# A change to a kernel

A Trainium2 kernel in Tile. Each change is traced through the code before it is run; then its result is given, and at the end why.

## The inputs

The reference program's inputs, by name, type and shape:

~~~text
x: float32 [12500, 256]
src: int32 [200000]
dst: int32 [200000]
L0_gnn_W_pre: float32 [256, 256]
L0_gnn_b_pre: float32 [256]
L0_gnn_W1: float32 [256, 256]
L0_gnn_b1: float32 [256]
L0_gnn_W2: float32 [256, 256]
L0_gnn_b2: float32 [256]
L0_gnn_W_post: float32 [256, 256]
L0_gnn_b_post: float32 [256]
L1_gnn_weight: float32 [256, 256]
L1_gnn_attn_l: float32 [4, 64]
L1_gnn_attn_r: float32 [4, 64]
~~~

## The kernel

This version passes the check below. Parts that the changes do not touch are left out, as marked.

~~~python
from contextlib import ExitStack
import concourse.bass as bass
import concourse.tile as tile
from concourse import mybir
from concourse._compat import with_exitstack
from concourse.masks import make_identity
F32 = mybir.dt.float32
BF16 = mybir.dt.bfloat16
I32 = mybir.dt.int32
AF = mybir.ActivationFunctionType
ALU = mybir.AluOpType
AX = mybir.AxisListType
PSUM = bass.MemoryType.PSUM
DRAM = bass.MemoryType.DRAM
P = 128
# ... lines 16 to 18 left out
def general_path(
# ... lines 20 to 24 left out
    w_pre: bass.AP,
    b_pre: bass.AP,
    w1: bass.AP,
    b1: bass.AP,
# ... lines 29 to 36 left out
):
    nc = tc.nc
    N, D = x.shape
    (E,) = src.shape
    H, C = attn_l.shape
    KC = D // P
    WT = 2
    WN = WT * P
    NW = -(-N // WN)
    NT = NW * WT
    ET = -(-E // P)
    EG = -(-ET // P)
    U = -(-E // (NW * P)) + 2
    assert EG * P >= ET + U and N <= E and D == H * C
    DA = D + 2 * H
    const = ctx.enter_context(tc.tile_pool(name="const", bufs=1))
    work = ctx.enter_context(tc.tile_pool(name="work", bufs=2))
    psum = ctx.enter_context(tc.tile_pool(name="psum", bufs=2, space=PSUM))
    dram = ctx.enter_context(tc.tile_pool(name="dram", bufs=1, space=DRAM))
# ... lines 56 to 58 left out
    ident = const.tile([P, P], F32, name="ident")
    make_identity(nc, ident)
    iota_n = const.tile([P, WN], F32, name="iota_n")
    nc.gpsimd.iota(iota_n, pattern=[[1, WN]], base=0, channel_multiplier=0,
# ... lines 63 to 69 left out
    dinv = const.tile([P, NT], F32, name="dinv")
# ... lines 71 to 80 left out
    with tc.tile_pool(name="prep", bufs=1) as prep:
# ... lines 82 to 98 left out
        wp = load_w(w_pre, "wp")
        bp = const.tile([P, KC], F32, name="bp")
        nc.scalar.dma_start(bp, b_pre.rearrange("(k p) -> p k", p=P))
        wa = load_w(w1, "wa")
# ... lines 103 to 105 left out
        nc.scalar.activation(src_f, src_r, AF.Copy)
        for g0 in range(0, EG, 4):
            g1 = min(g0 + 4, EG)
            for f, t in ((dst_f, dst_t), (src_f, src_t)):
                pt = psum.tile([P, 4, P], F32, name="pt")
                for g in range(g0, g1):
                    nc.tensor.transpose(pt[:, g - g0, :], f[:, g, :], ident)
                nc.vector.tensor_copy(t[:, g0 * P:g1 * P],
                                      pt[:, :g1 - g0, :].rearrange("p a b -> p (a b)"))
        nc.vector.tensor_copy(dst_i, dst_t[:, :NT])
        nc.vector.tensor_scalar(al_i, src_t[:, :NT], float(DA // H), float(D // H),
                                op0=ALU.mult, op1=ALU.add)
# ... lines 118 to 120 left out
        nc.vector.scalar_tensor_tensor(real, dst_f, float(NOWHERE), dst_f,
                                       op0=ALU.is_lt, op1=ALU.mult)
# ... lines 123 to 125 left out
        nc.gpsimd.iota(lo, pattern=[[0, EG], [WN, NW]], base=0, channel_multiplier=0,
                       allow_small_or_imprecise_dtypes=True)
        number = prep.tile([P, EG, NW], F32, name="number")
        nc.gpsimd.iota(number, pattern=[[P, EG], [0, NW]], base=0, channel_multiplier=1,
                       allow_small_or_imprecise_dtypes=True)
        may = prep.tile([P, EG, NW], F32, name="may")
        nc.vector.tensor_tensor(may, t_max[:, :, None].to_broadcast([P, EG, NW]), lo, ALU.is_ge)
        nc.vector.tensor_scalar(lo, lo, float(WN - 1), None, op0=ALU.add)
        below = prep.tile([P, EG, NW], F32, name="below")
        nc.vector.tensor_tensor(below, t_min[:, :, None].to_broadcast([P, EG, NW]), lo, ALU.is_le)
        nc.vector.tensor_mul(may, may, below)
        ends = prep.tile([P, EG, NW], F32, name="ends")
        nc.vector.scalar_tensor_tensor(ends, number, 1.0, may, op0=ALU.add, op1=ALU.mult)
        nc.vector.scalar_tensor_tensor(number, number, -float(NOWHERE), may,
                                       op0=ALU.add, op1=ALU.mult)
        both = prep.tile([P, 2, NW], F32, name="both")
        nc.vector.tensor_reduce(both[:, 0, :], number.rearrange("p g w -> p w g"), AX.X, ALU.min)
        nc.vector.tensor_reduce(both[:, 1, :], ends.rearrange("p g w -> p w g"), AX.X, ALU.max)
        col = prep.tile([NW, 2], F32, name="col")
        for i, op in ((0, ALU.min), (1, ALU.max)):
            pb = psum.tile([NW, P], F32, name="pt")
            nc.tensor.transpose(pb, both[:, i, :], ident)
# ... lines 148 to 150 left out
        for i in range(2):
            pc = psum.tile([1, NW], F32, name="pm")
            nc.tensor.transpose(pc, col[:, i:i + 1], ident[:NW, :NW])
            nc.vector.tensor_copy(bounds[:, i, :], pc)
    with tc.tile_pool(name="deg", bufs=1) as deg:
# ... lines 156 to 169 left out
        for t0 in range(0, ET, B):
# ... lines 171 to 173 left out
            for v, hot, m in ((place, hot_p, P), (tile_of, hot_t, NT)):
                nc.vector.tensor_tensor(hot[:, :n, :],
                                        v[:, t0:t0 + n, None].to_broadcast([P, n, m]),
                                        iota_b[:, None, :m].to_broadcast([P, n, m]), ALU.is_equal)
# ... lines 178 to 182 left out
        nc.vector.reciprocal(dinv, root)
    def load_x(w, name):
        t = work.tile([P, WT, D], F32, name=name, bufs=3)
        n0, n1 = w * WN, min((w + 1) * WN, N)
        k, r = divmod(n1 - n0, P)
        if k < WT:
            nc.vector.memset(t[:, k:, :], 0.0)
        if k:
            nc.sync.dma_start(t[:, :k, :],
                              x[n0:n0 + k * P, :].rearrange("(c p) d -> p c d", p=P))
        if r:
            nc.sync.dma_start(t[:r, k, :], x[n0 + k * P:n1, :])
        return t
    def normed(v):
        stats = work.tile([P, WT, 6], F32, name="stats")
        mv = work.tile([P, WT, 2], F32, name="mv")
        for c in range(WT):
            nc.vector.bn_stats(stats[:, c, :], v[:, c, :])
            nc.vector.bn_aggr(mv[:, c, :], stats[:, c, :])
        dev = work.tile([P, WT], F32, name="dev")
        nc.scalar.activation(dev, mv[:, :, 1], AF.Sqrt, bias=eps)
        nc.vector.reciprocal(dev, dev)
        h = work.tile([P, WT, D], F32, name="h")
        for c in range(WT):
            nc.vector.tensor_scalar(h[:, c, :], v[:, c, :], mv[:, c, 0:1], dev[:, c:c + 1],
                                    op0=ALU.subtract, op1=ALU.mult)
        return h
    def relu_turned(h):
        pt = psum.tile([P, KC, WT, P], F32, name="pt")
        for k in range(KC):
            for c in range(WT):
                nc.tensor.transpose(pt[:, k, c, :], h[:, c, k * P:(k + 1) * P], ident)
# ... lines 215 to 221 left out
    def to_table(ht, w_sb, w, table):
        for c in range(WT):
# ... lines 224 to 226 left out
            nc.vector.tensor_scalar(rows[:, t, :], po, dinv[:, t:t + 1], None, op0=ALU.mult)
        nc.gpsimd.dma_start(table[w * WN:(w + 1) * WN, :].rearrange("(c p) d -> p c d", p=P),
                            rows[:, w * WT:(w + 1) * WT, :])
    def add_edges(table):
        with tc.tile_pool(name="edges", bufs=2) as ep:
# ... lines 232 to 238 left out
                    to = ep.tile([P, U], F32, name="to")
# ... lines 240 to 258 left out
    def received(w, bias):
        h = work.tile([P, WT, D], F32, name="h")
        for c in range(WT):
            t = w * WT + c
            nc.vector.scalar_tensor_tensor(h[:, c, :], rows[:, t, :], dinv[:, t:t + 1], bias,
                                           op0=ALU.mult, op1=ALU.add)
        return h
    for w in range(NW):
        ht = relu_turned(normed(load_x(w, "xt")))
        pm = psum.tile([P, KC, WN], F32, name="pm")
        for m in range(KC):
            for k in range(KC):
                nc.tensor.matmul(pm[:, m, :], wp[:, k, m * P:(m + 1) * P], ht[:, k, :],
                                 start=(k == 0), stop=(k == KC - 1))
        h1 = work.tile([P, KC, WN], F32, name="h1")
        for m in range(KC):
            nc.scalar.activation(h1[:, m, :], pm[:, m, :], AF.Identity, bias=bp[:, m:m + 1])
        to_table(h1, wa, w, table1)
    wb = load_w(w2, "wb")
    b1r = load_row(b1, "b1r")
# ... lines 279 to 293 left out
    for w in range(NW):
        xb = load_x(w, "xt")
# ... lines 296 to 304 left out
        for c in range(WT):
            pm = psum.tile([P, DA], F32, name="pm")
            times(ht, wg, c, pm)
            nc.scalar.activation(got[:, c, :], pm, AF.Copy)
        nc.sync.dma_start(table3[w * WN:(w + 1) * WN, :].rearrange("(c p) d -> p c d", p=P), got)
    G = 7
    left = table3[:].rearrange("n (a h) -> (n a) h", h=H)
    with tc.tile_pool(name="att", bufs=2) as ap:
        for t0 in range(0, NT, G):
# ... lines 314 to 325 left out
            nc.vector.scalar_tensor_tensor(s[:, :g, :], s[:, :g, :], SLOPE, s[:, :g, :],
                                           op0=ALU.mult, op1=ALU.max)
            m = ap.tile([P, G], F32, name="m")
            nc.vector.tensor_reduce(m[:, :g], s[:, :g, :], AX.X, ALU.max)
            nc.vector.tensor_sub(s[:, :g, :], s[:, :g, :],
                                 m[:, :g, None].to_broadcast([P, g, H]))
# ... lines 332 to 334 left out
            nc.vector.tensor_mul(s[:, :g, :], s[:, :g, :],
                                 m[:, :g, None].to_broadcast([P, g, H]))
            res = ap.tile([P, G, D], F32, name="res", bufs=3)
            for j in range(g):
                part = ap.tile([P, H, C], F32, name="part")
                nc.vector.tensor_mul(part, xa[:, j, :D].rearrange("p (h c) -> p h c", h=H),
                                     s[:, j, :, None].to_broadcast([P, H, C]))
                mix = ap.tile([P, C], F32, name="mix")
                nc.vector.tensor_reduce(mix, part.rearrange("p h c -> p c h"), AX.X, ALU.add)
                nc.vector.tensor_add(res[:, j, :].rearrange("p (h c) -> p h c", h=H),
                                     rows[:, t0 + j, :].rearrange("p (h c) -> p h c", h=H),
                                     mix[:, None, :].to_broadcast([P, H, C]))
# ... lines 347 to 353 left out
def fast_path(
# ... lines 355 to 360 left out
    w_pre: bass.AP,
    b_pre: bass.AP,
    w1: bass.AP,
    b1: bass.AP,
# ... lines 365 to 372 left out
):
    nc = tc.nc
    N, D = x.shape
    (E,) = src.shape
    H, C = attn_l.shape
    KC = D // P
    J = 14
    CE = J * P
    NCH = -(-E // CE)
    NT = -(-N // P)
    assert D == H * C
# ... lines 384 to 389 left out
    D1 = D + 4
    DA = D + 2 * H
    DR = D + H
    G = 7
    NG = NT // G
    assert NG * G == NT
    nj = [min(J, -(-(E - c * CE) // P)) for c in range(NCH)]
    complete = [min(max((M * c - LAG) // P, 0), NT) for c in range(NCH)] + [NT]
    assert NCH <= P and complete[NCH - 1] >= NT - 2
    const = ctx.enter_context(tc.tile_pool(name="fconst", bufs=1))
    dram = ctx.enter_context(tc.tile_pool(name="fdram", bufs=1, space=DRAM))
    table1 = dram.tile([NT * P, D1], F32, name="ftable1")
# ... lines 402 to 405 left out
    assert AC * J == NT and AC * CE <= E and XW < NT
# ... lines 407 to 410 left out
    roots = dram.tile([NT, P], F32, name="roots")
    ident = const.tile([P, P], F32, name="fident")
    make_identity(nc, ident)
    iota_w = const.tile([P, P], F32, name="iota_w")
    nc.gpsimd.iota(iota_w, pattern=[[1, P]], base=0, channel_multiplier=0,
# ... lines 416 to 423 left out
    dinv = const.tile([P, NT], F32, name="fdinv")
    dinv2 = const.tile([P, NT], F32, name="fdinv2")
    root_t = const.tile([NT, P], F32, name="root_t")
# ... lines 427 to 435 left out
    nc.gpsimd.iota(lane, pattern=[[0, 1]], base=0, channel_multiplier=1,
                   allow_small_or_imprecise_dtypes=True)
    wf = const.tile([P, KC, D], F32, name="wf")
    bb = const.tile([2, D], F32, name="bb")
    RAW = 4
    KR = RAW * J
    assert KR <= P and KR * P <= E
    lohi = dram.tile([2, KR, P], BF16, name="lohi")
    ring = ctx.enter_context(ExitStack())
    gp = ring.enter_context(tc.tile_pool(name="fgots", bufs=1))
    d_src = gp.tile([P, KR], F32, name="d_src")
    raw_mv = gp.tile([P, KR, 2], F32, name="raw_mv")
    raw_sc = gp.tile([P, KR], F32, name="raw_sc")
# ... lines 449 to 452 left out
    def new_got():
        return gp.tile([P, J, D1], F32, name="fgot", bufs=RAW + 1)
    raw = [new_got() for c in range(RAW)]
    def raw_stats(c):
# ... lines 457 to 460 left out
        k = slice(c * J, (c + 1) * J)
        nc.scalar.activation(raw_sc[:, k], raw_mv[:, k, 1], AF.Sqrt, bias=eps)
    def raw_ends(c, both):
        lo, hi = both[:, :CE], both[:NT, CE:2 * CE]
        for v, n, i in ((lo, P, 0), (hi, NT, 1)):
            nc.sync.dma_start(v, lohi[i, c * J:(c + 1) * J, :].rearrange(
# ... lines 467 to 470 left out
    def raw_sources(c, ends, m, new_psum):
        lo, hi = ends
        for j0 in range(0, J, 4):
            j1 = min(j0 + 4, J)
            e = slice(j0 * P, j1 * P)
# ... lines 476 to 478 left out
            nc.vector.scalar_tensor_tensor(m[:NT, e], hi[:, e], lane[:NT], pt,
                                           op0=ALU.is_equal, op1=ALU.mult)
# ... lines 481 to 485 left out
    def raw_scaled(c):
        k = slice(c * J, (c + 1) * J)
        nc.vector.reciprocal(raw_sc[:, k], raw_sc[:, k])
        nc.vector.tensor_mul(raw_sc[:, k], raw_sc[:, k], d_src[:, k])
        nc.vector.scalar_tensor_tensor(raw_mv[:, k, 0], raw_mv[:, k, 0], -1.0, raw_sc[:, k],
                                       op0=ALU.mult, op1=ALU.mult)
        nc.vector.tensor_copy(raw[c][:, :, D], d_src[:, k])
        for j in range(J):
            v = raw[c][:, j, :D]
            i = c * J + j
            nc.scalar.activation(v, v, AF.Relu, bias=raw_mv[:, i, 0:1], scale=raw_sc[:, i:i + 1])
    with tc.tile_pool(name="fprep", bufs=1) as prep:
        LB = 16
        R = 2 * LB
        NL = 2 * LAG + P
        L = 7
        c_of = [0, 28, 56, 84, 105, NCH]
        NPT = len(c_of) - 1
        CP = [c_of[k + 1] - c_of[k] for k in range(NPT)]
        Q = [n // L for n in CP]
        I = J * max(Q)
        BLOCK = 4 * max(CP)
        JB = [min(BLOCK // n, J) for n in CP]
        NA = NT * P // LB
        AW = [(n * M + NL) // LB + 2 for n in CP]
        AW = [n + n % 2 for n in AW]
        assert all(n % L == 0 for n in CP) and M % LB == 0 and max(AW) <= 256
        a_of = [max(M * c - LAG, 0) // LB for c in c_of[:-1]]
        w_of = [0] + [((M * c - LAG) // P) // G * G for c in c_of[1:-1]] + [NT]
        last = E - (NCH - 1) * CE
        edges = ExitStack()
        rows_p = edges.enter_context(tc.tile_pool(name="frows", bufs=1))
        def load_edges(e, pad, name):
            t = rows_p.tile([NCH, CE], I32, name=name)
            if last < CE:
                nc.vector.memset(t[:, last:], pad)
            some = (NCH - 1) // 16 * 16
            for c0, c1 in ((0, some), (some, NCH - 1)):
                nc.sync.dma_start(t[c0:c1, :],
                                  e[c0 * CE:c1 * CE].rearrange("(c e) -> c e", e=CE))
            nc.sync.dma_start(t[NCH - 1:NCH, :last], e[None, (NCH - 1) * CE:])
            return t
        early_t = rows_p.tile([KR, 5 * P], F32, name="early")
# ... lines 529 to 548 stand in the diff
            for k in range(fetched, min(fetched + n, KR)):
                c, j = divmod(k, J)
                nc.gpsimd.indirect_dma_start(
# ... lines 552 to 564 stand in the diff
            g = len(xs)
            n0, n1 = g * G * P, min((g + 1) * G * P, N)
# ... lines 567 to 573 stand in the diff
            nc.sync.dma_start(xt[:, :k, :D],
                              x[n0:n0 + k * P, :].rearrange("(c p) d -> p c d", p=P))
            if r:
                nc.sync.dma_start(xt[:r, k, :D], x[n0 + k * P:n1, :])
            xs.append(xt)
        for g in range(XB):
            load_x()
            if g == 1:
                src_r = load_edges(src, 0, "fsrc_r")
        def new_hot_n():
            return prep.tile([I, L * max(AW)], BF16, name="hot_n", bufs=2)
        zeros = new_hot_n()[:1, :512]
        nc.gpsimd.memset(zeros, 0.0)
        slide = prep.tile([P, 2 * I - 1], BF16, name="slide")
        nc.gpsimd.memset(slide, 0.0)
        nc.gpsimd.memset(slide[:, I - 1:I], 1.0)
        iota_r = prep.tile([P, R, BLOCK], BF16, name="iota_r")
        nc.gpsimd.iota(iota_r, pattern=[[1, R], [0, BLOCK]], base=0, channel_multiplier=0,
                       allow_small_or_imprecise_dtypes=True)
        perm = prep.tile([NCH, NPT, max(Q), L], F32, name="perm")
        nc.gpsimd.memset(perm, 0.0)
        for k in range(NPT):
            p = perm[:, k, :Q[k], :]
            nc.gpsimd.affine_select(out=p, in_=p, compare_op=ALU.not_equal, fill=1.0,
                                    base=-c_of[k], pattern=[[-L, Q[k]], [-1, L]],
                                    channel_multiplier=1)
        mean = prep.tile([NCH, 1], F32, name="fmean")
        nc.gpsimd.iota(mean, pattern=[[0, 1]], base=-LAG, channel_multiplier=M,
                       allow_small_or_imprecise_dtypes=True)
        nc.gpsimd.tensor_scalar(mean, mean, 0.0, None, op0=ALU.max)
        mean_i = prep.tile([NCH, 1], I32, name="mean_i")
# ... lines 605 to 617 stand in the diff
        low = prep.tile([NCH, J], F32, name="low")
        nc.vector.tensor_copy(low, low_i)
        near = rows_p.tile([NCH, CE], F32, name="near_f")
        nc.vector.tensor_tensor(near.rearrange("c (j e) -> c j e", e=P),
                                dst_r.rearrange("c (j e) -> c j e", e=P),
                                low[:, :, None].to_broadcast([NCH, J, P]), ALU.subtract)
        by_kq = prep.tile([NCH, NPT, max(Q)], F32, name="by_kq")
        nc.vector.tensor_reduce(by_kq, perm, AX.X, ALU.add)
        by_kl = prep.tile([NCH, NPT, L], F32, name="by_kl")
        nc.vector.tensor_reduce(by_kl, perm.rearrange("c k q l -> c k l q"), AX.X, ALU.add)
        low_q = [prep.tile([NCH, J, q], F32, name=f"low_q{k}") for k, q in enumerate(Q)]
        for k, q in enumerate(Q):
            nc.gpsimd.tensor_mul(low_q[k], low[:, :, None].to_broadcast([NCH, J, q]),
                                 by_kq[:, k, None, :q].to_broadcast([NCH, J, q]))
        iota_a = prep.tile([I, L, max(AW)], BF16, name="iota_a")
        nc.gpsimd.iota(iota_a, pattern=[[0, L], [1, max(AW)]], base=0, channel_multiplier=0,
                       allow_small_or_imprecise_dtypes=True)
        base = prep.tile([NCH, 1], F32, name="base")
        nc.vector.tensor_copy(base, dst_r[:, 0:1])
        nc.vector.tensor_scalar(mean_i, mean_i, ~(P - 1), None, op0=ALU.bitwise_and)
        fetch(2)
# ... lines 639 to 641 left out
        mv = prep.tile([P, NT, 2], F32, name="fmv")
        sc = prep.tile([P, NT], F32, name="fsc")
        nb = prep.tile([P, NT], F32, name="fnb")
        def offsets():
            off = prep.tile([NCH, 1], F32, name="off")
            nc.gpsimd.tensor_copy(off, mean_i)
            nc.gpsimd.tensor_scalar(off, off, float(P * NT), None, op0=ALU.min)
            nc.gpsimd.tensor_sub(off, base, off)
            ok = prep.tile([NCH, 2], F32, name="ok")
            nc.gpsimd.tensor_sub(keeps[:, 1:2], mean, base)
            nc.gpsimd.tensor_scalar(keeps[:, 0:1], keeps[:, 1:2], 0.0, None, op0=ALU.is_le)
            nc.gpsimd.tensor_scalar(keeps[:, 1:2], keeps[:, 1:2], float(NL), float(P), op0=ALU.add,
                                    op1=ALU.min)
            nc.gpsimd.tensor_scalar(ok[:, 0:1], off, 0.0, None, op0=ALU.is_ge)
            nc.gpsimd.tensor_scalar(ok[:, 1:2], off, float(OFF), None, op0=ALU.is_le)
            for i in range(2):
                nc.gpsimd.tensor_mul(keeps[:, 0:1], keeps[:, 0:1], ok[:, i:i + 1])
            nc.gpsimd.tensor_scalar(off, off, 0.0, float(OFF), op0=ALU.max, op1=ALU.min)
            return off
        with tc.tile_pool(name="wpsum", bufs=2, space=PSUM) as psum:
            wpt = prep.tile([P, KC, D], F32, name="wpt")
            for k in range(KC):
                pt = psum.tile([P, D], F32, name="fw")
                for i in range(KC):
                    nc.tensor.transpose(pt[:, i * P:(i + 1) * P], wp[:, i, k * P:(k + 1) * P],
                                        ident)
                nc.scalar.activation(wpt[:, k, :], pt, AF.Copy)
            for i in range(KC):
                pw = psum.tile([P, D], F32, name="fw")
                for k in range(KC):
                    nc.tensor.matmul(pw, wpt[:, k, i * P:(i + 1) * P], wa[:, k, :],
                                     start=(k == 0), stop=(k == KC - 1))
                nc.scalar.activation(wf[:, i, :], pw, AF.Copy)
            pw = psum.tile([P, D], F32, name="fw")
            for k in range(KC):
                nc.tensor.matmul(pw[:1, :], bp[:, k:k + 1], wa[:, k, :], start=(k == 0),
                                 stop=(k == KC - 1))
            nc.scalar.activation(bb[:1, :], pw[:1, :], AF.Copy)
        with tc.tile_pool(name="fpsum", bufs=2, space=PSUM) as psum, \
                tc.tile_pool(name="cpsum", bufs=1, space=PSUM) as cpsum:
            AB = -(-NA // 512)
            count = [cpsum.tile([R, 512], F32, name=f"count{i}") for i in range(AB)]
            for i in range(AB):
                nc.tensor.matmul(count[i], zeros[:, :R], zeros, start=True, stop=False,
                                 skip_group_check=True)
            def turned(rows, t, copy):
                for j0 in range(0, J, 4):
                    n = min(4, J - j0)
                    pt = psum.tile([P, 4, NCH], F32, name="ft")
                    for j in range(j0, j0 + n):
                        nc.tensor.transpose(pt[:, j - j0, :], rows[:, j * P:(j + 1) * P],
                                            ident[:NCH, :NCH])
                    copy(t[:, j0:j0 + n, :], pt[:, :n, :])
            def by_act(o, i):
                nc.scalar.activation(o, i, AF.Copy)
# ... lines 697 to 699 left out
            for k, q in enumerate(Q):
                nc.tensor.matmul(pa[:J * q, k, :], low_q[k].rearrange("c j q -> c (j q)"),
                                 by_kl[:, k, :], start=True, stop=True)
                nc.scalar.activation(a_bf[:J * q, k, :], pa[:J * q, k, :], AF.Copy,
                                     scale=1.0 / LB, bias=-float(a_of[k]))
            def turn_to():
                to_f = dst_r.bitcast(F32)
                nc.vector.tensor_scalar(to_f, dst_r, base, None, op0=ALU.subtract)
                turned(to_f, to_t.rearrange("p c j -> p j c"), by_act)
            def turn_src():
                src_f = src_r.bitcast(F32)
                nc.scalar.activation(src_f, src_r, AF.Copy)
                turned(src_f, src_t.rearrange("p c j -> p j c"), by_act)
            flipped = set()
            def flip(g):
                if g not in flipped:
                    flipped.add(g)
                    nc.vector.reciprocal(sc[:, g * G:(g + 1) * G], sc[:, g * G:(g + 1) * G])
            def stats(g):
                w0 = g * G
                st = prep.tile([P, G, 6], F32, name="fstats", bufs=2)
                for i in range(G):
                    nc.vector.bn_stats(st[:, i, :], xs[g][:, i, :D])
                if g:
                    flip(g - 1)
                for i in range(G):
                    nc.vector.bn_aggr(mv[:, w0 + i, :], st[:, i, :])
                nc.scalar.activation(sc[:, w0:w0 + G], mv[:, w0:w0 + G, 1], AF.Sqrt, bias=eps)
            parts = {}
            def count_block(k, j0):
                m = min(JB[k], J - j0)
                n, q_n, rows = CP[k], Q[k], J * Q[k]
                hot = prep.tile([P, R * BLOCK], BF16, name="hot_r", bufs=2)
                hot = hot[:, :R * m * n].rearrange("p (r j c) -> p r j c", j=m, c=n)
                near = near_t[:, None, j0:j0 + m, c_of[k]:c_of[k + 1]]
                nc.vector.tensor_tensor(
                    hot, near.to_broadcast([P, R, m, n]),
                    iota_r[:, :, :m * n].rearrange("p r (j c) -> p r j c", c=n), ALU.is_equal)
                if j0 == 0:
                    parts[k] = cpsum.tile([I, R, L], F32, name="tiles", bufs=2)[:rows]
                for j in range(m):
                    for q in range(q_n):
                        i = (j0 + j) * q_n + q
                        nc.tensor.matmul(parts[k], slide[:, I - 1 - i:I - 1 - i + rows],
                                         hot[:, :, j, q * L:(q + 1) * L], start=(i == 0),
                                         stop=(i == rows - 1))
            def place(k):
                rows, aw = J * Q[k], AW[k]
                tiles = prep.tile([I, R, L], BF16, name="tiles_b", bufs=2)[:rows]
                nc.scalar.activation(tiles, parts[k], AF.Copy)
                hot = new_hot_n()
                hot = hot[:rows, :L * aw].rearrange("i (l a) -> i l a", a=aw)
                nc.vector.tensor_tensor(hot, a_bf[:rows, k, :, None].to_broadcast([rows, L, aw]),
                                        iota_a[:rows, :, :aw], ALU.is_equal)
                a0, a1 = a_of[k], min(a_of[k] + aw, NA)
                for i in range(a0 // 512, -(-a1 // 512)):
                    b0, b1 = max(a0, i * 512), min(a1, (i + 1) * 512)
                    for l in range(L):
                        nc.tensor.matmul(count[i][:, b0 - i * 512:b1 - i * 512], tiles[:, :, l],
                                         hot[:, l, b0 - a0:b1 - a0], start=False, stop=False,
# ... lines 760 to 769 stand in the diff
                        i, o = divmod(a, 512)
                        m = min(end - a, 512 - o)
                        by_act(cs[r0:r0 + R, a - a0:a - a0 + m], count[i][:, o:o + m])
                        a += m
                parts[k] = psum.tile([P, NT], F32, name="fdegs", bufs=1)
                cq = cs.rearrange("r (w q) -> r q w", q=BQ)
                for q in range(BQ):
                    nc.tensor.matmul(parts[k][:, :nw], sel[:, q, :], cq[:, q, :],
                                     start=(q == 0), stop=(q == BQ - 1))
            def norms(k):
                w0, w1 = w_of[k], w_of[k + 1]
                nc.scalar.activation(deg[:, w0:w1], parts[k][:, :w1 - w0], AF.Copy, bias=1.0)
# ... lines 782 to 803 stand in the diff
                    if both and i % 2:
                        nc.vector.tensor_scalar(h, h, sc[:, w:w + 1], nb[:, w:w + 1],
                                                op0=ALU.mult, op1=ALU.add)
                        nc.vector.tensor_scalar(h, h, 0.0, None, op0=ALU.max)
                    else:
                        nc.scalar.activation(h, h, AF.Relu, bias=nb[:, w:w + 1],
                                             scale=sc[:, w:w + 1])
                nc.sync.dma_start(
                    table1[g * G * P:(g + 1) * G * P, :].rearrange("(c p) d -> p c d", p=P), t)
            blocks = [(k, j0) for k in range(NPT) for j0 in range(0, J, JB[k])]
            stats(0)
            n_stats, due, late = 1, [], None
            def one_more():
                nonlocal n_stats
                if n_stats < len(xs):
                    stats(n_stats)
# ... lines 820 to 833 stand in the diff
                    due.append((s + 2, k - 1 if k and j0 == 0 else k))
# ... lines 835 to 841 stand in the diff
                    turn_src()
                    edges.close()
# ... lines 844 to 852 stand in the diff
            while n_stats < NG or due:
# ... lines 854 to 863 stand in the diff
            nc.vector.tensor_copy(parts_d[:, 1, :], rest)
            nc.vector.tensor_sub(rest, rest, parts_d[:, 1, :])
            nc.vector.tensor_copy(parts_d[:, 2, :], rest)
            raw_hots(lohi_0)
            raw_sources(0, lohi_0, iota_r.rearrange("p r b -> p (r b)").bitcast(F32),
                        lambda: psum.tile([P, 4 * P], F32, name="ft"))
            raw_scaled(0)
            nc.vector.reciprocal(dinv2, deg)
        edges.close()
        wpsum = ctx.enter_context(ExitStack())
        psum = wpsum.enter_context(tc.tile_pool(name="kpsum", bufs=1, space=PSUM))
        pk = psum.tile([1, 2, P], F32, name="ft")
        nc.tensor.transpose(pk[:, 0, :NCH], off, ident[:NCH, :NCH])
        nc.vector.tensor_copy(offs, pk[:, 0, :NCH])
        some = prep.tile([P, 1], F32, name="degs")
        nc.vector.tensor_reduce(some, deg, AX.X, ALU.add)
        nc.tensor.transpose(pk[:, 1, :], some, ident)
        nc.vector.tensor_reduce(counted, pk[:, 1, :], AX.X, ALU.add)
        nc.vector.tensor_scalar(counted, counted, float(E + NT * P), None, op0=ALU.is_equal)
        wide = prep.tile([NCH, P], F32, name="wide")
        nc.vector.tensor_copy(wide, base.to_broadcast([NCH, P]))
        pb = psum.tile([P, NCH], F32, name="fb")
        nc.tensor.matmul(pb, wide, ident[:NCH, :NCH], start=True, stop=True)
        nc.vector.tensor_copy(base_b, pb)
        nc.vector.tensor_scalar(row_i, base_b[:, :AC], lane, float(XW * P - 1), op0=ALU.add,
                                op1=ALU.min)
# ... lines 890 to 896 stand in the diff
    b2c = const.tile([P, KC], F32, name="fb2c")
    bob = const.tile([P, D], F32, name="fbob")
    wg = const.tile([P, KC, DA], F32, name="fwg")
    def check_chunks(work, psum):
        last = E - (NCH - 1) * CE
        far = work.tile([P, 2, NCH], F32, name="far2", bufs=1)
        nc.vector.tensor_reduce(far[:, 0, :], to_t, AX.X, ALU.min)
        c, (n, r) = NCH - 1, divmod(last, P)
        nc.vector.tensor_reduce(far[:, 1, :c], to_t[:, :c, :], AX.X, ALU.max)
        nc.vector.tensor_reduce(far[:, 1, c:], to_t[:, c, None, :n], AX.X, ALU.max)
        if r:
            nc.vector.tensor_tensor(far[:r, 1, c:], far[:r, 1, c:], to_t[:r, c, n:n + 1], ALU.max)
        pt = psum.tile([P, KC + 2, P], F32, name="fpt", bufs=1)
        for i in range(2):
            nc.tensor.transpose(pt[:NCH, i, :], far[:, i, :], ident)
        ends = work.tile([NCH, 2], F32, name="far_ends", bufs=1)
        nc.vector.tensor_reduce(ends[:, 0:1], pt[:NCH, 0, :], AX.X, ALU.min)
        nc.vector.tensor_reduce(ends[:, 1:2], pt[:NCH, 1, :], AX.X, ALU.max)
        nc.vector.tensor_scalar(ends[:, 0:1], ends[:, 0:1], 0.0, None, op0=ALU.is_ge)
        nc.vector.tensor_tensor(ends[:, 1:2], ends[:, 1:2], keeps[:, 1:2], ALU.is_lt)
        nc.vector.tensor_mul(ends[:, 0:1], ends[:, 0:1], ends[:, 1:2])
        nc.vector.tensor_mul(ends[:, 0:1], ends[:, 0:1], keeps[:, 0:1])
        nc.tensor.transpose(pt[:1, 2, :NCH], ends[:, 0:1], ident[:NCH, :NCH])
        kept = work.tile([1, 1], F32, name="n_kept", bufs=1)
        nc.vector.tensor_reduce(kept, pt[:1, 2, :NCH], AX.X, ALU.add)
        nc.vector.tensor_add(kept, kept, counted)
        nc.vector.tensor_scalar(bad_row, kept, -1.0, float(NCH + 1), op0=ALU.mult, op1=ALU.add)
    def first_chunk():
        n0 = (NT - TW) * P
        for i in range(TW):
            nc.vector.tensor_scalar(from_0[:, i, :], src_t[:, 0, :], float(n0 + i * P), None,
                                    op0=ALU.subtract)
        nc.vector.tensor_scalar(src_0, src_t[:, 0, :], n0 - 1, None, op0=ALU.min)
        nc.vector.tensor_scalar(to_0, from_0[:, 0, :], 0.0, float(NOWHERE), op0=ALU.is_ge,
# ... lines 931 to 936 stand in the diff
        nc.scalar.dma_start(bob, b_post.partition_broadcast(P))
        for i, a in enumerate((attn_r, attn_l)):
            ar = work.tile([P, D], F32, name="far", bufs=1)
            nc.scalar.dma_start(ar, a.rearrange("h c -> (h c)").partition_broadcast(P))
            for k in range(KC):
                prod = work.tile([P, H, C], F32, name="fprod", bufs=1)
                nc.vector.tensor_mul(prod.rearrange("p h c -> p (h c)"), wg[:, k, :D], ar)
                nc.vector.tensor_reduce(wg[:, k, D + i * H:D + (i + 1) * H], prod, AX.X,
                                        ALU.add)
    def convolve(ep, table, stride, width, ahead, with_sum, psum, prepare, finish, lacking=False,
                 raw=()):
        state = {"w": 0, "n": 0}
        due, taken = [], {}
        new_rows = [max(min(P, NT * P - P * w - BW), 0) for w in range(NT)]
        def at(t, step, fills=None, then=None):
            d = {"t": t, "n": state["n"], "step": step, "fills": fills, "then": then}
            state["n"] += 1
            due.append(d)
            return d
# ... lines 956 to 971 left out
            sbuf = work.tile([1, LW_BUF], F32, name="sbuf", bufs=2) if with_sum else None
# ... lines 973 to 979 left out
        def turn_sums(rows, i, v):
            for k in range(KC):
                nc.tensor.transpose(v["pt"][:, i * KC + k, :], rows[:, k * P:(k + 1) * P], ident)
            if with_sum:
                nc.tensor.transpose(v["ps"][:, i, :], rows[:, D:D + 1], ident)
        def new_turned(v):
            v["pt"] = psum.tile([P, 2 * KC, P], F32, name="fturn", bufs=1)
            if with_sum:
                v["ps"] = psum.tile([1, 2, P], F32, name="fsum", bufs=1)
        state["buf"], state["at"] = new_buf(), 0
        for n0 in range(0, BW, P):
# ... lines 991 to 994 left out
            if with_sum:
                nc.vector.tensor_copy(state["buf"][1][:, n0:n0 + n], v["ps"][:, 0, :n])
# ... lines 997 to 1007 left out
        def one_hots(h, to):
            n = to.shape[1]
            nc.vector.tensor_tensor(h, iota_p[:, None, :].to_broadcast([P, n, P]),
                                    to[:, :, None].to_broadcast([P, n, P]), ALU.is_equal)
# ... lines 1012 to 1020 left out
        def late_sums():
# ... lines 1022 to 1024 left out
            assert stride == TW * P
# ... lines 1026 to 1033 left out
            nc.scalar.activation(many, px, AF.Copy)
            return many, [load_rows((NT - TW + i) * P, P) for i in range(TW)]
        def close(c, acc, t):
            sb = work.tile([P, width], F32, name="fsums", bufs=3)
            nc.scalar.activation(sb, acc, AF.Copy)
# ... lines 1039 to 1045 left out
            def add(now):
                buf, sbuf = state["buf"]
                off = nc.values_load(offs[0:1, c:c + 1], engines=(mybir.EngineType.DVE,),
# ... lines 1049 to 1051 left out
                b = buf[:, :, at0:at0 + BW][:, :, bass.ds(off, P)]
                nc.vector.tensor_add(b, b, v["pt"][:, :KC, :])
                if with_sum:
                    b = sbuf[:, at0:at0 + BW][:, bass.ds(off, P)]
                    nc.vector.tensor_add(b, b, v["ps"][:, 0, :])
                shift(now)
            def shift(now):
# ... lines 1059 to 1065 left out
                if w + 1 < NT:
                    nxt, nxs, a = buf, sbuf, a + P
                    if a + BW > LW_BUF:
# ... lines 1069 to 1071 left out
                        else:
                            nc.scalar.activation(nxt[:, :, :BW - P], buf[:, :, a0:], AF.Copy)
                        if with_sum:
                            nc.scalar.activation(nxs[:, :BW - P], sbuf[:, a0:], AF.Copy)
                    new = slice(a + BW - P, a + BW)
# ... lines 1077 to 1080 left out
                    if with_sum:
                        if rows is None:
                            nc.vector.memset(nxs[:, new], 0.0)
                        else:
                            nc.vector.tensor_copy(nxs[:, new], v["ps"][:, 1, :])
# ... lines 1086 to 1114 left out
        assert KC == TW
# ... lines 1116 to 1146 left out
    def in_psum(psum, w, name, shape, other, other_shape, bufs=1):
        if w + 1 < NT:
            return psum.tile(shape, F32, name=name, bufs=1)
        return psum.tile(other_shape, F32, name=other, bufs=bufs)
    def fills(w, name):
        return name if w + 1 < NT else name + "_last"
    def prepare1(work, w):
        fs = work.tile([2, P], F32, name="fins", bufs=4)
        nc.sync.dma_start(fs[1:2, :], root_t[w:w + 1, :])
        return fs
    def finish1(work, psum, w, buf, sbuf, fs):
        nc.vector.tensor_copy(fs[:1, :], sbuf[:, :P])
        v = {}
        def d():
# ... lines 1161 to 1163 left out
            nc.tensor.matmul(po, fs, bb, start=False, stop=True)
        def e():
            o = work.tile([P, D], F32, name="fo", bufs=3)
            nc.scalar.activation(o, v["po"], AF.Relu, scale=dinv2[:, w:w + 1])
# ... lines 1168 to 1173 left out
    with tc.tile_pool(name="psum1", bufs=1, space=PSUM) as psum, \
            tc.tile_pool(name="edges1", bufs=1) as ep, \
            tc.tile_pool(name="fwork1", bufs=2) as work:
        convolve(ep, table1, D1, D + 1, 4, True, psum, lambda w: prepare1(work, w),
                 lambda w, b, s, pre, _: finish1(work, psum, w, b, s, pre), raw=raw)
    ring.close()
    ap = ctx.enter_context(tc.tile_pool(name="fatt", bufs=2))
# ... lines 1181 to 1183 left out
    assert J % G == 0 and FROM > XW + 2 and FROM + J < NT - LW
# ... lines 1185 to 1187 left out
    def prepare2(work, w):
        n = min(P, N - w * P)
        rb = work.tile([P, P], F32, name="rb", bufs=3)
        nc.sync.dma_start(rb, roots[w:w + 1, :].rearrange("a p -> (a p)").partition_broadcast(P))
# ... lines 1192 to 1196 left out
    def finish2(work, psum, w, buf, pre, bias):
# ... lines 1198 to 1205 left out
        def e():
            y = work.tile([P, KC, P], F32, name="fy", bufs=1)
            for m in range(KC):
                nc.vector.scalar_tensor_tensor(y[:, m, :], v["root"], b2c[:, m:m + 1],
                                               v["pz"][:, m, :], op0=ALU.mult, op1=ALU.add)
# ... lines 1211 to 1218 left out
        def g():
            x2 = v["x2"] = work.tile([P, D], F32, name="fx2", bufs=3)
            nc.vector.scalar_tensor_tensor(x2, v["po"], dinv[:, w:w + 1], v["x"],
                                           op0=ALU.mult, op1=ALU.add)
# ... lines 1223 to 1225 left out
            mv = v["mv"] = work.tile([P, 2], F32, name="mv2")
            nc.vector.bn_aggr(mv, st)
            v["sc"] = work.tile([P, 1], F32, name="sc2")
            nc.scalar.activation(v["sc"], mv[:, 1:2], AF.Sqrt, bias=eps)
        def h():
            nc.vector.reciprocal(v["sc"], v["sc"])
            v["nb"] = work.tile([P, 1], F32, name="nb2")
            nc.vector.scalar_tensor_tensor(v["nb"], v["mv"][:, 0:1], -1.0, v["sc"],
                                           op0=ALU.mult, op1=ALU.mult)
            v["h"] = work.tile([P, D], F32, name="h2")
            nc.scalar.activation(v["h"], v["x2"], AF.Relu, bias=v["nb"], scale=v["sc"])
        def i():
            pt = v["pt2"] = in_psum(psum, w, "fpt", [P, KC, P], "fturn", [P, 2 * KC, P])
            for k in range(KC):
                nc.tensor.transpose(pt[:, k, :], v["h"][:, k * P:(k + 1) * P], ident)
        def k():
            v["ht"] = work.tile([P, KC, P], F32, name="ht2")
            nc.scalar.activation(v["ht"], v["pt2"][:, :KC, :], AF.Copy)
# ... lines 1244 to 1250 left out
        def r():
# ... lines 1252 to 1255 left out
            nc.scalar.activation(xa[:, d0:], v["px"], AF.Copy)
# ... lines 1257 to 1265 left out
        if 0 <= t < J:
# ... lines 1267 to 1272 left out
            def copied():
                nc.scalar.activation(early[t // G][:, t % G, :], v["ends"], AF.Copy)
# ... lines 1275 to 1289 left out
    with tc.tile_pool(name="psum2", bufs=1, space=PSUM) as psum, \
            tc.tile_pool(name="fwork2", bufs=2) as work, \
            tc.tile_pool(name="edges2", bufs=1) as ep:
# ... lines 1293 to 1306 left out
    with tc.tile_pool(name="fmixes", bufs=2) as mp, \
            tc.tile_pool(name="apsum", bufs=1, space=PSUM) as psum:
# ... lines 1309 to 1316 left out
        assert G == 7 and J % G == 0
        def keep(g):
# ... lines 1319 to 1331 left out
        def ends_of(g):
# ... lines 1333 to 1339 left out
            for i in range(n):
# ... lines 1341 to 1346 left out
                nc.scalar.activation(xa[:, i, :], px, AF.Copy)
        def mix(g):
            (t0, n), xa, xr = groups[g], ends.pop(g)[:, :groups[g][1], :], kept.pop(g)
# ... lines 1350 to 1360 left out
            nc.vector.scalar_tensor_tensor(s, s, SLOPE, s, op0=ALU.mult, op1=ALU.max)
            m = mp.tile([P, G], F32, name="fm")[:, :n]
            nc.vector.tensor_reduce(m, s, AX.X, ALU.max)
            nc.vector.tensor_sub(s, s, m[:, :, None].to_broadcast([P, n, H]))
# ... lines 1365 to 1368 left out
            nc.vector.tensor_mul(share, s, m[:, :, None].to_broadcast([P, n, H]))
# ... lines 1370 to 1374 left out
            for v, o in ((near, 0), (far, h2)):
                nc.vector.tensor_mul(v.rearrange("p h g c -> p g h c"), xh[:, :, o:o + h2, :],
                                     share[:, :, o:o + h2, None].to_broadcast([P, n, h2, C]))
# ... lines 1378 to 1384 left out
            nc.vector.tensor_add(res.rearrange("p g (h c) -> p g h c", h=H),
                                 xr.rearrange("p g (h c) -> p g h c", h=H),
                                 mixed[:, :, None, :].to_broadcast([P, n, H, C]))
# ... lines 1388 to 1394 left out
        assert H == 4
        for g in range(len(groups) + 2):
            if g < len(groups):
                keep(g)
# ... lines 1399 to 1401 left out
def kernel_body(tc, *args):
    nc = tc.nc
    with tc.tile_pool(name="flag", bufs=1) as flag:
# ... lines 1405 to 1434 left out
~~~

## The check

Each version is built for the chip and then run in the instruction-level simulator with its race detector on. The run must end, and the outputs must be finite and agree with the reference within bounds. A version can fail by a data race, a semaphore race, a deadlock, NaN or inf, wrong values, a read of memory that it has not written, or a refusal by the build. The simulator fills memory that was never written with NaN and refuses most reads of bytes that still belong to an earlier tile. Tile gives a tile its slot at its first write; tiles of one tag take their slots in the order in which the code first writes them, while other ready work may be reordered; a deadlock over slots is found when the kernel is built. The race detector takes semaphore waits and drains, with what follows from them, as order. Queue order serves between TensorE's matmuls and transposes, except in the row-tile case below; on another engine it does not order a compute instruction's write after an earlier compute instruction's read, whatever the distance. It also counts as data races, when nothing orders them, two engines on one PSUM bank and 32-partition quadrant, reads included; two matmuls from different row tiles of one tiling mode into one bank and quadrant; and two Pool instructions in which different Q7 cores both read or both write the same 16 partitions, the cores being counted from each operand's start partition. A wait on an engine's compute instruction covers its earlier compute instructions. Most reads of SBUF or PSUM bytes last written under another tensor's name are refused, padding included.

## Change 1, to the kernel above

~~~diff
--- before.py
+++ after.py
@@ -529,20 +529,26 @@
         early_i = early_t.bitcast(I32)
         src_e, lo_e, hi_e = (early_i[:KR, i * P:(i + 1) * P] for i in range(3))
         nc.scalar.dma_start(src_e, src[:KR * P].rearrange("(t p) -> t p", p=P))
+        wp = prep.tile([P, KC, D], F32, name="fwp")
+        nc.scalar.dma_start(wp, w_pre.rearrange("(k p) n -> p k n", p=P))
+        wa = prep.tile([P, KC, D], F32, name="fwa")
+        nc.scalar.dma_start(wa, w1.rearrange("(k p) n -> p k n", p=P))
+        bp = prep.tile([P, KC], F32, name="fbp")
+        nc.scalar.dma_start(bp, b_pre.rearrange("(k p) -> p k", p=P))
+        nc.scalar.dma_start(bb[1:2, :], b1[None, :])
         dst_r = load_edges(dst, NOWHERE, "fdst_r")
         src_ef = early_t[:KR, 3 * P:4 * P]
-        nc.vector.tensor_copy(src_ef, src_e)
+        nc.scalar.activation(src_ef, src_e, AF.Copy)
         raw_i = prep.tile([P, KR], I32, name="raw_i")
         with tc.tile_pool(name="epsum", bufs=1, space=PSUM) as psum:
             pe = psum.tile([P, KR], F32, name="fe")
             nc.tensor.transpose(pe, src_ef, ident[:KR, :KR])
-            nc.vector.tensor_copy(raw_i, pe)
+            nc.scalar.activation(raw_i, pe, AF.Copy)
         early_b = early_t.bitcast(BF16)[:KR, 8 * P:10 * P].rearrange("t (i p) -> t i p", p=P)
         nc.vector.tensor_scalar(lo_e, src_e, P - 1, None, op0=ALU.bitwise_and)
         nc.vector.tensor_scalar(hi_e, src_e, P.bit_length() - 1, None, op0=ALU.arith_shift_right)
         nc.vector.tensor_copy(early_b[:, 0, :], lo_e)
         nc.vector.tensor_copy(early_b[:, 1, :], hi_e)
-        nc.scalar.dma_start(lohi.rearrange("i t p -> t i p"), early_b)
         fetched = 0
         def fetch(n):
             nonlocal fetched
@@ -552,13 +558,6 @@
                     out=raw[c][:, j, :D], out_offset=None, in_=x[:],
                     in_offset=bass.IndirectOffsetOnAxis(ap=raw_i[:, k:k + 1], axis=0))
             fetched = min(fetched + n, KR)
-        wp = prep.tile([P, KC, D], F32, name="fwp")
-        nc.scalar.dma_start(wp, w_pre.rearrange("(k p) n -> p k n", p=P))
-        wa = prep.tile([P, KC, D], F32, name="fwa")
-        nc.scalar.dma_start(wa, w1.rearrange("(k p) n -> p k n", p=P))
-        bp = prep.tile([P, KC], F32, name="fbp")
-        nc.scalar.dma_start(bp, b_pre.rearrange("(k p) -> p k", p=P))
-        nc.scalar.dma_start(bb[1:2, :], b1[None, :])
         xs = []
         XB, XM = 4, 3
         def load_x():
@@ -567,7 +566,8 @@
             low = g % (XB + XM) < XB
             pool = prep if low else more
             xt = pool.tile([P, G, D1], F32, name="fxt", bufs=XB if low else XM)
-            nc.gpsimd.memset(xt[:, :, D:], 0.0)
+            if g < XB + XM:
+                nc.gpsimd.memset(xt[:, :, D:], 0.0)
             k, r = divmod(n1 - n0, P)
             if k < G:
                 nc.gpsimd.memset(xt[:, k:, :], 0.0)
@@ -605,13 +605,18 @@
         nc.gpsimd.tensor_copy(mean_i, mean)
         fetch(4)
         sel = prep.tile([2 * R, P // LB, P], F32, name="sel")
-        def selects(r0, base, keep):
-            s = sel[r0:r0 + R]
-            nc.gpsimd.memset(s, 0.0)
-            nc.gpsimd.affine_select(out=s, in_=s, compare_op=ALU.not_equal, fill=1.0, base=base,
-                                    pattern=[[-LB, P // LB], [1, P]], channel_multiplier=-1)
-            nc.gpsimd.affine_select(out=s, in_=s, compare_op=ALU.is_ge, fill=0.0, base=keep[1],
-                                    pattern=[[0, P // LB], [0, P]], channel_multiplier=keep[0])
+        BQ = P // LB
+        cols = prep.tile([P, R * BLOCK], BF16, name="hot_r", bufs=2).bitcast(F32)
+        cols = cols[:, :BQ * 2 * R].rearrange("p (q r) -> p q r", q=BQ)
+        nc.vector.memset(cols, 0.0)
+        for r0 in (0, 2 * R - LB):
+            nc.vector.tensor_copy(cols[:, :, r0:r0 + LB], ident.rearrange("p (q r) -> p q r", q=BQ))
+        with tc.tile_pool(name="spsum", bufs=2, space=PSUM) as psum:
+            for q0 in range(0, BQ, 4):
+                ps = psum.tile([2 * R, 4, P], F32, name="fsel")
+                for q in range(4):
+                    nc.tensor.matmul(ps[:, q, :], cols[:, q0 + q, :], ident, start=True, stop=True)
+                nc.scalar.activation(sel[:, q0:q0 + 4, :], ps, AF.Copy)
         low_i = prep.tile([NCH, J], I32, name="low_i")
         nc.vector.tensor_scalar(low_i, dst_r.rearrange("c (j e) -> c j e", e=P)[:, :, 0],
                                 ~(LB - 1), None, op0=ALU.bitwise_and)
@@ -760,10 +765,9 @@
                                          skip_group_check=True)
                 w0, w1 = w_of[k], w_of[k + 1]
                 nw = w1 - w0
-                BQ = P // LB
                 cs = prep.tile([2 * R, nw * BQ], F32, name=f"counted{k}")
                 if w0 == 0:
-                    nc.gpsimd.memset(cs[R:, 0:1], 0.0)
+                    nc.vector.memset(cs[R:, 0:1], 0.0)
                 for r0, a0 in ((0, w0 * BQ), (R, w0 * BQ - 1)):
                     a, end = max(a0, 0), a0 + nw * BQ
                     while a < end:
@@ -782,22 +786,35 @@
                 nc.scalar.activation(root[:, w0:w1], deg[:, w0:w1], AF.Sqrt)
                 nc.vector.reciprocal(dinv[:, w0:w1], root[:, w0:w1])
                 to_scale.extend(range(w0 // G, w1 // G))
-            to_scale = []
+            to_scale, scaled = [], 0
+            def make_scales():
+                nonlocal scaled
+                g0, g1 = scaled, min(n_stats - (n_stats < NG), len(to_scale) + done)
+                if g1 <= g0:
+                    return
+                for g in range(g0, g1):
+                    flip(g)
+                ws = slice(g0 * G, g1 * G)
+                nc.gpsimd.tensor_mul(sc[:, ws], sc[:, ws], dinv[:, ws])
+                nc.gpsimd.tensor_mul(nb[:, ws], mv[:, ws, 0], sc[:, ws])
+                nc.gpsimd.tensor_scalar(nb[:, ws], nb[:, ws], -1.0, None, op0=ALU.mult)
+                scaled = g1
+            done = 0
             def refill(g):
                 if XB + XM <= len(xs) < NG:
                     assert len(xs) < g + XB + XM
                     load_x()
             def scale(both):
+                nonlocal done
+                make_scales()
                 g = to_scale.pop(0)
+                done += 1
+                assert g < scaled
                 t = xs[g]
                 ws = slice(g * G, (g + 1) * G)
-                flip(g)
                 if g:
                     refill(g)
-                nc.gpsimd.tensor_mul(sc[:, ws], sc[:, ws], dinv[:, ws])
-                nc.gpsimd.tensor_mul(nb[:, ws], mv[:, ws, 0], sc[:, ws])
-                nc.gpsimd.tensor_scalar(nb[:, ws], nb[:, ws], -1.0, None, op0=ALU.mult)
-                nc.gpsimd.tensor_copy(t[:, :, D], dinv[:, g * G:(g + 1) * G])
+                nc.scalar.activation(t[:, :, D], dinv[:, ws], AF.Copy)
                 for i in range(G):
                     w = g * G + i
                     h = t[:, i, :D]
@@ -820,14 +837,13 @@
                     n_stats += 1
             for s, (k, j0) in enumerate(blocks):
                 count_block(k, j0)
-                if s in (1, 2):
-                    selects(*((0, 0, [-1, LB - 1]), (R, LB, [1, -LB]))[s - 1])
                 if to_scale and to_scale[0] + 1 < n_stats:
                     scale(False)
                 if s % 2 == 0:
                     one_more()
                 if due and due[0][0] <= s:
                     norms(due.pop(0)[1])
+                    make_scales()
                 if late is not None:
                     place(late)
                     late = None
@@ -835,7 +851,7 @@
                 if j0 + JB[k] >= J:
                     late = k
                 if s == 3:
-                    off = offsets()
+                    nc.scalar.dma_start(lohi.rearrange("i t p -> t i p"), early_b)
                 if s == 1:
                     turn_to()
                 if s == 2:
@@ -844,9 +860,8 @@
                     more = edges.enter_context(tc.tile_pool(name="fmore", bufs=1))
                     for g in range(XM):
                         load_x()
-                fetch(3)
+                fetch(2)
             place(late)
-            fetch(KR)
             lohi_0 = raw_ends(0, prep.tile([P, R * BLOCK], BF16, name="hot_r", bufs=2))
             raw_stats(0)
             due.append((len(blocks), late))
@@ -854,10 +869,13 @@
                 if to_scale and to_scale[0] + 1 < n_stats:
                     scale(False)
                 one_more()
+                fetch(2)
                 if due:
                     norms(due.pop(0)[1])
             while to_scale:
                 scale(True)
+            fetch(KR)
+            off = offsets()
             rest = prep.tile([P, NT], F32, name="fdeg2")
             nc.vector.tensor_copy(parts_d[:, 0, :], dinv)
             nc.vector.tensor_sub(rest, dinv, parts_d[:, 0, :])
@@ -890,7 +908,6 @@
         pr = psum.tile([NT, P], F32, name="fr")
         nc.tensor.transpose(pr, root, ident)
         nc.vector.tensor_copy(root_t, pr)
-        nc.sync.dma_start(roots, root_t)
         wpsum.close()
     wb = const.tile([P, KC, D], F32, name="fwb")
     wo = const.tile([P, KC, D], F32, name="fwo")
@@ -931,6 +948,7 @@
                                 op1=ALU.mult)
         nc.vector.tensor_add(to_0, to_0, to_t[:, 0, :])
     def load_late(work):
+        nc.sync.dma_start(roots, root_t)
         for t, w in ((wb, w2), (wo, w_post), (wg[:, :, :D], w_gat)):
             nc.scalar.dma_start(t, w.rearrange("(k p) n -> p k n", p=P))
         nc.scalar.dma_start(b2c, b2.rearrange("(k p) -> p k", p=P))
~~~

### Trace

1. Hunks in order, no judgement.
- Weight loads `wp`, `wa`, `bp`, `bb[1:2, :]` move before `dst_r`; `src_ef` and `raw_i` are now written by ScalarE; the `lohi` store is taken out there.
- The old weight loads are removed.
- `load_x`: the memset of `xt[:, :, D:]` now runs only for `g < XB + XM`.
- `selects` on Pool is replaced by `cols` (tag `hot_r`), eight matmuls into `fsel` (pool `spsum`) and copies into `sel`.
- `BQ` moves up; the `cs[R:, 0:1]` memset moves to VectorE.
- `make_scales` batches flip, `sc` and `nb`; column D of `t` is written by ScalarE from `dinv`.
- In the block loop the `selects` calls go, `make_scales()` follows `norms`, the `lohi` store sits at s == 3, and `fetch(3)` becomes `fetch(2)`.
- `fetch(KR)` and `offsets()` move after the scale loops.
- The `roots` store moves into `load_late`.

2. First hunk. `nc.scalar.activation(src_ef, src_e, AF.Copy)` reads int32 in SBUF and writes fp32; node indices are far below 2^24, so fp32 is exact. `raw_i` is a ScalarE read of PSUM written to SBUF as int32, whole numbers only. Both operands are legal, since ScalarE reads PSUM. `wp`, `wa` and `bp` are still written before the `wpsum` block reads them.

3. Selector. What was `sel` before? Rows 0..15 held 1 where p = 16q + r. In the second half, local r from 16 to 31 (rows 48..63) held 1 where p = 16q + r − 16. Now `cols[p, q, r] = ident[p, 16q + r]` for r in 0..15, and again at r0 = 2R − LB = 48. With out = lhsT.T @ rhs, `ps[r, q, p]` = `ident[p, 16q + r]`, and rows 48..63 repeat it. Rows 16..47 come from the `cols` memset and give zero. The same matrix results. Trips q0 = 0 and 4 cover q = 0..7. `ps` holds 4 × 128 fp32 = 2048 bytes per partition, one bank. Each matmul is its own start/stop group on disjoint columns, so a cleared written-bit costs nothing.
   `cols` space: with max(CP) at least 28, BLOCK is at least 112, so the tile has at least 3584 bf16 = 1792 fp32; 512 are used. `ident` is written before by `make_identity`. This part holds.

4. `make_scales` counts. `scale(False)` needs `to_scale[0] + 1 < n_stats`. First trip: done = 0, g = 0, n_stats at least 2, so g1 = min(n_stats − 1, len + 0) is at least 1 and `assert g < scaled` holds. Middle trip g = 3: n_stats is at least 5, g1 at least 4. Last: n_stats = NG, nothing is subtracted, g1 = NG. Could a group be inverted twice? `flip` is guarded by `flipped`, and only groups up to n_stats − 2 are flipped early; the later `stats(g)` calls `flip(g - 1)` on one not yet flipped, or is stopped by the set. The `dinv` columns of `ws` are written by `norms` before they enter `to_scale`. The arithmetic is unchanged.

5. Gathers. `raw_stats(0)` now runs before `fetch(KR)`. It reads `raw[0]`, gather indices 0..13. Issued by then: 2 + 4 plus 2 per block. With J = 14 and JB = 4 for n = 28 there are four blocks for each of the first three parts alone, so at least 6 + 24 = 30. That covers 14. The rest are issued before the block ends.

6. `offsets()` reads `mean`, `mean_i` and `base`, all `prep` tiles, which outlive the move; `off` is first used in the transpose into `pk`, and `keeps` in `check_chunks`. The memset of `cs[R:, 0:1]` starts at partition 32; the second copy loop begins at a = 0, column 1, so column 0 is still supplied. `roots` is read in `prepare2`; the call of `load_late` is in left-out lines, so its place is not judged.

7. `lohi` store. `early_b` is a view of `early_t`, a tile of `rows_p`, which lives in `edges`. At s == 2 the code does `turn_src()` and `edges.close()`, then opens `fmore` and loads three `fxt` tiles. At s == 3 it issues `nc.scalar.dma_start(lohi..., early_b)`. That reads a tile of a closed pool. If the release waits on all accessors, the later store included, the `fmore` tiles wait for it and the bytes survive. The printed lines do not show whether the builder allows an access after the close. This is a possible fault, a refusal or a read of foreign bytes.

8. The `xt` padding. D1 = D + 4. Who writes columns D..D+3 of a tile with g at least 7? The DMA writes `xt[:, :k, :D]`, and `nc.gpsimd.memset(xt[:, k:, :], 0.0)` runs only when k < G, for rows c >= k. The conditional memset is skipped. In `scale`, `nc.scalar.activation(t[:, :, D], dinv[:, ws], AF.Copy)` supplies column D alone. Columns D+1..D+3 have no writer.

9. Does g = 7 happen? `AC * J == NT` with J = 14 and G = 7 gives NG = 2·AC, even. Four loads plus three in `fmore` all need real rows, and every scaled group comes from `to_scale`, which reaches NG; so NG is at least 8. `refill(1)` sees `XB + XM <= len(xs) < NG` at 7 and calls `load_x()` with g = 7; 7 % 7 = 0 < 4, so it takes a `prep` slot, the one that `xs[0]` leaves.

10. Is the padding read? The store is `nc.sync.dma_start(table1[g * G * P:(g + 1) * G * P, :]..., t)`; `table1` is `[NT * P, D1]`, and `t` is the whole `[P, G, D1]` tile. All four tail columns are read. For g = 7 the bytes at D+1..D+3 of rows c < k are zeros written for `xs[0]`, an earlier tile. The chip would give zeros, but the check refuses most reads of bytes that still belong to an earlier tile, padding included. For g = 0..6 the memset is there, so the failure first shows at the store of group 7.

11. Slots. Tile 7 waits for the `table1` store of group 0, which is issued in `scale(0)` before `refill(1)`. No cycle appears there.

12. Weighing. The missing writer in step 8 is met on every schedule, at the eighth group's store to `table1`. The closed-pool read in step 7 comes earlier in code but rests on builder behaviour; it could turn the result into a build refusal, or be the same kind of failure. The forecast is a refused read of an earlier tile's bytes.

Verdict before the run: it reads memory that it has not written, or goes out of bounds (chance of passing: 7 in 100).

### Result

The version read memory that it had not written, or went out of bounds.

~~~text
RuntimeError: Attempt to read data for sbuf tensor fxt_714 (id: 96) accessed memory that's potentially conflicting with
  - fxt_149 (line 568, 
~~~

## Trying a fix

Steps 8 to 10 found this: `fxt_714` is the tile whose padding is read, and `fxt_149`, from line 568, is the earlier tile that still owns bytes there; the rest is cut. Every tile needs its own padding write, so the memset in `load_x` must lose its condition.

~~~diff
--- before.py
+++ after.py
@@ -567,6 +567,5 @@
             pool = prep if low else more
             xt = pool.tile([P, G, D1], F32, name="fxt", bufs=XB if low else XM)
-            if g < XB + XM:
-                nc.gpsimd.memset(xt[:, :, D:], 0.0)
+            nc.gpsimd.memset(xt[:, :, D:], 0.0)
             k, r = divmod(n1 - n0, P)
             if k < G:
~~~

Each `fxt` tile, refills included, now has its four tail columns written before the store to `table1`; ScalarE then overwrites column D, in an order that Tile keeps. No space is added. The added Pool memsets wait for the slot's earlier store, already issued, so no cycle appears. The remaining risk is a hidden fault, such as the `early_b` store after `edges.close()` or the place of the `roots` store, but the build accepted both. Chance of passing: 84 in 100.

The patched version passed the check.

The pass confirms that the missing padding write was the refused read, and that no second fault trips the check. The patch satisfies the check, as each `fxt` tile again zeroes its own tail, but the bytes that are stored should be the same zeros with or without it. It restores the memsets of the refilled tiles with the waits that belong to them, and so gives up that part of the change. A store of D + 1 columns might also serve, if the left-out readers of `table1` skip the rest. The patched version was not run on a chip.

## Why change 1 failed

The rule comes from the check's text: most reads of bytes last written under another tensor's name are refused, padding included. Before the change, the unconditional `nc.gpsimd.memset(xt[:, :, D:], 0.0)` gave each tile its own write.

Only the checker objects. Slots of the tag have one shape, and nothing printed writes columns D+1 to D+3 except zero memsets, so a chip would store zeros there as before (not run).

The trace in hindsight. Steps 8 to 10 decided it. Step 9's bound holds: seven loads that each need real rows give NG of at least 7, and NG = 2·AC is even, so NG is at least 8. Recounted, 6 + 24 = 30 gathers and 512 of 1792 words hold too. Step 7 doubted the store of `early_b` after `edges.close()`; the patched version keeps that store and passes, so the builder takes it and the check finds no foreign bytes. Step 6 left the place of `load_late` open, which the pass also settles for the check.

To carry over. When a change limits a padding memset to the first use of each rotating slot, check that every later tile of the tag writes, under its own name, every byte that is later read from it, for example by a whole-tile store.
